# A change to a kernel

A Trainium2 kernel in raw Bass for eight cores. Each change is traced through the code before it is run; then its result is given, and at the end why.

## The inputs

The reference program's inputs, by name, type and shape, before any split over the cores:

~~~text
L0_attn_x: float32 [1, 8192, 2048]
L0_attn_Wq: float32 [2048, 2048]
L0_attn_Wk: float32 [512, 2048]
L0_attn_Wv: float32 [512, 2048]
L0_attn_Wo: float32 [2048, 2048]
L0_ffn_W_router: float32 [2048, 8]
L0_ffn_W_gate: float32 [2048, 5504]
L0_ffn_W_up: float32 [2048, 5504]
L0_ffn_W_down: float32 [5504, 2048]
L0_ffn_sA_gate: float32 [2048, 8]
L0_ffn_sB_gate: float32 [8, 5504]
L0_ffn_sA_up: float32 [2048, 8]
L0_ffn_sB_up: float32 [8, 5504]
L0_ffn_sA_down: float32 [5504, 8]
L0_ffn_sB_down: float32 [8, 2048]
L0_ffn_A_gate: float32 [8, 2048, 8]
L0_ffn_B_gate: float32 [8, 8, 5504]
L0_ffn_A_up: float32 [8, 2048, 8]
L0_ffn_B_up: float32 [8, 8, 5504]
L0_ffn_A_down: float32 [8, 5504, 8]
L0_ffn_B_down: float32 [8, 8, 2048]
L0_ffn_expert_bias: float32 [8]
~~~

## The kernel

This version passes the check below. Parts that the changes do not touch are left out, as marked.

~~~python
import math
import numpy as np
import ml_dtypes
from contextlib import ExitStack
import concourse.bass as bass
import concourse.mybir as mybir
from concourse.bass_utils import run_bass_kernel_spmd
F32 = mybir.dt.float32
BF16 = mybir.dt.bfloat16
AF = mybir.ActivationFunctionType
ALU = mybir.AluOpType
AX = mybir.AxisListType
BF = ml_dtypes.bfloat16
D = 2048
NT = 8192
NCORE = 8
TPC = NT // NCORE
NMY = TPC // 128
NALL = NT // 128
NH = 16
NKV = 4
HD = 128
KV = 512
DFF = 5504
NDFF = DFF // 128
T0 = 8
T1 = T0 + TPC // 128
NCB = D // 128
NG = NALL // 2
NU = 2 * NH
NQ = 4
NCH = 11
C_EPS_LN = 0
C_EPS_RMS = 1
C_QBIAS = 2
C_VNEPS = 4
RMS_EPS = float(np.finfo(np.float32).eps)
class Tally:
    def __init__(self):
        self.n = 0
    def up(self):
        self.n += 1
        return 1
def build():
    nc = bass.Bass("TRN2", target_bir_lowering=False, dynamic_dma_scratch_size=8192)
    x_my = nc.dram_tensor("x_my", [NT, D], F32, kind="ExternalInput").ap()
    wq_r = nc.dram_tensor("wq_r", [NH, 128, D], F32, kind="ExternalInput").ap()
    wk_r = nc.dram_tensor("wk_r", [NKV, 128, D], F32, kind="ExternalInput").ap()
    wvT = nc.dram_tensor("wvT", [D, KV], F32, kind="ExternalInput").ap()
    woT = nc.dram_tensor("woT", [D, D], F32, kind="ExternalInput").ap()
    wg_r = nc.dram_tensor("wg_r", [NDFF, 128, D], F32, kind="ExternalInput").ap()
    wu_r = nc.dram_tensor("wu_r", [NDFF, 128, D], F32, kind="ExternalInput").ap()
    wd = nc.dram_tensor("wd", [DFF, D], F32, kind="ExternalInput").ap()
    rup = nc.dram_tensor("rup", [D, 152], F32, kind="ExternalInput").ap()
    vbg = nc.dram_tensor("vbg", [72, DFF], F32, kind="ExternalInput").ap()
    vbu = nc.dram_tensor("vbu", [72, DFF], F32, kind="ExternalInput").ap()
    udn = nc.dram_tensor("udn", [DFF, 72], F32, kind="ExternalInput").ap()
    vbd = nc.dram_tensor("vbd", [72, D], F32, kind="ExternalInput").ap()
    ebias = nc.dram_tensor("ebias", [128, 8], F32, kind="ExternalInput").ap()
    eye = nc.dram_tensor("eye", [128, 128], BF16, kind="ExternalInput").ap()
    out = nc.dram_tensor("out", [TPC, D], F32, kind="ExternalOutput").ap()
    qtd = nc.dram_tensor("qtd", [128, NH * TPC], BF16, kind="Internal").ap()
    vnd = nc.dram_tensor("vnd", [128, NKV * TPC], BF16, kind="Internal").ap()
    dnd = [nc.dram_tensor(f"dnd{i}", [4, 512], F32, kind="Internal").ap() for i in range(2)]
    rdd = [nc.dram_tensor(f"rdd{i}", [1, 512], F32, kind="Internal").ap() for i in range(2)]
    ctx = ExitStack()
    def ps(st, name, shape, dt):
        return st.enter_context(nc.psum_tensor(name, shape, dt))
    def sem(name):
        return ctx.enter_context(nc.semaphore(name))
    def at(off, name, shape, dt):
        return nc.alloc_sbuf_tensor_at(name, shape, dt, offset=off)
    CONST0 = 8320
    R0 = CONST0 + 1792
# ... lines 75 to 82 left out
    nshift = at(CONST0 + 1344, "nshift", [128, 8], F32)
# ... lines 84 to 87 left out
    ln3 = [at(CONST0 + 1696 + 32 * i, f"ln3_{i}", [128, 8], F32) for i in range(2)]
# ... lines 89 to 99 left out
    KVp = KV_sb[:, :].rearrange("p (k w) -> p k w", k=2 * NKV)
    xown = lambda cb: KVp[:, cb // 4, 3072 + (cb % 4) * TPC: 3072 + (cb % 4 + 1) * TPC]
    wqb = lambda h: KVp[:, 4 + h % 8 // 2, 3072 + 2048 * (h % 2):3072 + 2048 * (h % 2 + 1)]
    xs = [at(KV0 + 16384 * (4 + i) + 6144, f"xs{i}", [128, D], F32) for i in range(2)]
    xbuf = lambda t: xs[t - 2] if t in (2, 3) else xa[t % 2]
    vnh = lambda t: KVp[:, t - T0, 2048:2560]
    vnT_own = KVp[:, :, 2560:3072]
    YT_sb = at(R0, "YT_sb", [128, NH * TPC], BF16)
    qth = [at(R0 + 32768 + 2048 * i, f"qth{i}", [128, TPC], BF16) for i in range(2)]
    vnT_sb = at(R0 + 36864, "vnT_sb", [128, NKV * TPC], BF16)
    P_sb = [at(R0 + 45056 + 3072 * i, f"P_sb{i}", [128, 1536], BF16) for i in range(8)]
    pacc_sb = at(R0 + 69632, "pacc_sb", [128, 1536], F32)
    phl_sb = at(R0 + 75776, "phl_sb", [128, 1024], BF16)
    yraw_sb = at(R0 + 77824, "yraw_sb", [128, 512], F32)
    dnc_sb = at(R0 + 79872, "dnc_sb", [128, 512], F32)
    rdn_sb = at(R0 + 81920, "rdn_sb", [128, 512], F32)
    dv_sb = at(R0 + 83968, "dv_sb", [128, 512], F32)
    yv_sb = at(R0 + 86016, "yv_sb", [128, 512], BF16)
    dred_sb = at(R0 + 87040, "dred_sb", [128, 16], F32)
    rc_sb = at(R0 + 87104, "rc_sb", [128, 8], F32)
    wo_sb = at(KV0, "wo_sb", [128, NCB * D], BF16)
    xa2 = [at(UP0 + 8192 * i, f"xa2_{i}", [128, D], F32) for i in range(2)]
    xn2b = at(UP0 + 16384, "xn2b", [128, D], BF16)
    xn2T = at(TOP0, "xn2T", [128, NCB * TPC], BF16)
    L0 = R0 + 32768
    vbg_sb = at(L0, "vbg_sb", [72, DFF], BF16)
    vbu_sb = at(L0 + 11008, "vbu_sb", [72, DFF], BF16)
    vbd_sb = at(L0 + 22016, "vbd_sb", [72, D], BF16)
    t2s_sb = at(L0 + 26112, "t2s_sb", [72, TPC], BF16)
    udn_sb = at(L0 + 28160, "udn_sb", [128, NDFF * 72], BF16)
    rup_sb = at(L0 + 34368, "rup_sb", [128, NCB * 152], BF16)
    tgu_sb = at(L0 + 39232, "tgu_sb", [72, 3 * TPC], BF16)
    tgu = [at(L0 + 45376 + 448 * i, f"tgu{i}", [128, 216], BF16) for i in range(2)]
    GAP0 = UP0 + 22528
    SM0 = GAP0 + 8192
    bst3 = at(SM0, "bst3", [128, NMY * 24], F32)
    r_ex = [at(SM0 + 768 + 224 * i, f"r_ex{i}", [128, 8], F32) for i in range(2)]
    r_sc = [at(SM0 + 800 + 224 * i, f"r_sc{i}", [128, 8], F32) for i in range(2)]
    r_bi = [at(SM0 + 832 + 224 * i, f"r_bi{i}", [128, 8], F32) for i in range(2)]
    r_mx = [at(SM0 + 864 + 224 * i, f"r_mx{i}", [128, 8], F32) for i in range(2)]
    r_sum = [at(SM0 + 896 + 224 * i, f"r_sum{i}", [128, 8], F32) for i in range(2)]
    r_w9 = [at(SM0 + 928 + 224 * i, f"r_w9{i}", [128, 16], F32) for i in range(2)]
    hid = at(KV0, "hid", [128, NDFF * TPC], BF16)
    WGU = [GAP0, R0, R0 + 8192, R0 + 16384]
    wg_sb = [at(a, f"wg_sb{i}", [128, D], BF16) for i, a in enumerate(WGU)]
    wu_sb = [at(a + 4096, f"wu_sb{i}", [128, D], BF16) for i, a in enumerate(WGU)]
    WDQ = [R0 + 24576, R0 + 28672] + [R0 + 4096 * i for i in range(6)] + [L0 + 4096 * i for i in range(5)]
    wdq_sb = [at(a, f"wdq_sb{i}", [128, 4 * 512], BF16) for i, a in enumerate(WDQ)]
    ffn_sb = xn2T
    x2r = [at(a, f"x2r{i}", [128, D], F32) for i, a in enumerate((L0 + 28160, L0 + 36352, GAP0))]
    aC = ExitStack()
    tp_ps = [ps(aC, f"tp_ps{i}", [128, 1024], BF16) for i in range(2)]
    kq_ps = [ps(aC, f"kq_ps{i}", [128, 512], F32) for i in range(3)]
    ssq_ps = ps(aC, "ssq_ps", [128, 512], F32)
    vnT_ps = ssq_ps[:, 0:256].bitcast(BF16)
    v_ps = [ps(aC, f"v_ps{i}", [128, KV], F32) for i in range(2)]
    aC.close()
    bC = ExitStack()
    S_ps = [ps(bC, f"S_ps{i}", [128, 1536], F32) for i in range(2)]
    yT_ps = ps(bC, "yT_ps", [128, 512], F32)
    dn_ps = ps(bC, "dn_ps", [128, 512], F32)
    bC.close()
    cw = ExitStack()
    cps = [ps(cw, f"cps{i}", [128, 512], F32) for i in range(6)]
    ctp = ps(cw, "ctp", [128, 1024], BF16)
    rps = ps(cw, "rps", [128, 152], F32)
    tgT_ps = ctp[0:72, 0:384]
    cw.close()
    d1P = ExitStack()
# ... lines 169 to 174 left out
    opb = [ps(d2P, f"opb{i}", [128, 512], F32) for i in range(NMY)]
    ops = [opb[i] for i in (6, 7, 2, 3, 0, 1, 4, 5)]
    eye_in, ebias_in, consts_set = sem("eye_in"), sem("ebias_in"), sem("consts_set")
    x_in = [sem(f"x_in{i}") for i in range(4)]
# ... lines 179 to 190 left out
    pv_done, y_done, yraw_done = sem("pv_done"), sem("y_done"), sem("yraw_done")
    pacc_done, phl_done, dnc_done, yv_done = sem("pacc_done"), sem("phl_done"), sem("dnc_done"), sem("yv_done")
    dnd_out, dred_in, rc_done, rdd_out, rdn_in = sem("dnd_out"), sem("dred_in"), sem("rc_done"), sem("rdd_out"), sem("rdn_in")
    dot_done, dot_read, corr_done = sem("dot_done"), sem("dot_read"), sem("corr_done")
    xr_in = [sem("xr_in0"), sem("xr_in1")]
    wo_in, wo_done = sem("wo_in"), sem("wo_done")
    c_var, c_rstd, x2c_done, x2_stored = sem("c_var"), sem("c_rstd"), sem("x2c_done"), sem("x2_stored")
    c2_var, c2_neg = sem("c2_var"), sem("c2_neg")
    xn2_done, x2tp_done, xn2T_done = sem("xn2_done"), sem("x2tp_done"), sem("xn2T_done")
    rup_in, lora_in = sem("rup_in"), sem("lora_in")
    r_mm, lex_done, tgu_done = sem("r_mm"), sem("lex_done"), sem("tgu_done")
    tgT_mm, tgT_done = sem("tgT_mm"), sem("tgT_done")
    wgu_in = [sem(f"wgu_in{i}") for i in range(4)]
    gu_done, silu_done, hid_done, t2_done = sem("gu_done"), sem("silu_done"), sem("hid_done"), sem("t2_done")
    t2s_done = sem("t2s_done")
    wd_in = [sem(f"wd_in{i}") for i in range(13)]
    dch_done, q_done, ffn_done, fst_done = sem("dch_done"), sem("q_done"), sem("ffn_done"), sem("fst_done")
    x2_in = [sem(f"x2_in{i}") for i in range(3)]
    d_var, d_neg, d_rstd, out_done, out_stored = sem("d_var"), sem("d_neg"), sem("d_rstd"), sem("out_done"), sem("out_stored")
    dve_seq = sem("dve_seq")
    act_seq = sem("act_seq")
    SEQ = [(n, nh) for nh in range(2) for n in range(3)] + [(n, nh) for n in range(3, NDFF) for nh in range(2)]
    LAST = {n: max(s for s, k in enumerate(SEQ) if k[0] == n) for n in range(NDFF)}
    NS = len(SEQ)
    NB = NALL // 4
    JOBS = [("k", b, j) for b in range(4) for j in range(NKV)] + [("q", hf, h) for h in range(NH) for hf in range(2)] \
        + [("k", b, j) for b in range(4, NB) for j in range(NKV)]
    JOB = {k: i for i, k in enumerate(JOBS)}
    Q0 = JOB["q", 0, 0]
    USES = []
    for b in range(NB):
        i = JOB["k", b, 0]
        if b == 2:
            USES += [("vn", 8), ("job", i), ("vn", 9), ("job", i + 1), ("vn", 10), ("job", i + 2)]
        elif b == 3:
            USES += [("job", JOB["k", 2, 3]), ("vn", 11), ("vn", 12), ("job", i), ("vn", 13), ("job", i + 1),
                     ("vn", 14), ("job", i + 2), ("job", i + 3)]
            USES += [("job", Q0 + k) for k in range(2 * NH - 1)]
        else:
            if b == 4:
                USES += [("job", i - 1), ("vn", 15)]
            USES += [("job", i + j) for j in range(NKV)]
    FREED = {k: i + 1 for i, k in enumerate(USES)}
    NKT = NU * NALL
    NX = (NKT + 2) // 3
    tiles = lambda X: range(3 * X, min(3 * X + 3, NKT))
    DVE_X, ROUNDS, DOTS = [], {}, {}
    LAST_X = [(NALL * u + NALL - 1) // 3 for u in range(NU)]
    for u in range(NU):
# ... lines 240 to 243 left out
        for lo, hi in ((xa_ - 1, inside[1]), (inside[5], inside[9]), (inside[13], inside[17]), (inside[18], end)):
            after = inside[3] if hi == inside[1] else hi
            ks = [T for X in range(max(lo, 0), hi + 1) if X not in DVE_X[u] for T in tiles(X) if T // NALL == u]
            ROUNDS[after] = (u, ks, hi == inside[1], hi == end)
        if u >= 1:
            DOTS[inside[1]] = u - 1
    NADD = len(DVE_X[0]) - 1
    assert sorted(T for u, ks, a, z in ROUNDS.values() for T in ks) == \
        [T for T in range(NKT) if T // 3 not in DVE_X[T // NALL]]
    ROUND_N = {X: i + 1 for i, X in enumerate(sorted(ROUNDS))}
    UNIT_R = [ROUND_N[LAST_X[u]] for u in range(NU)]
    SUMMED = {T // 3: ROUND_N[X] for X in sorted(ROUNDS) for T in ROUNDS[X][1]}
    ADDED = {X: NADD * u + max(k, 1) for u in range(NU) for k, X in enumerate(DVE_X[u])}
    USED = {X: X + 1 for X in range(NX)}
    Y_N = {u: i + 1 for i, u in enumerate(u for u in range(NU) if u % 3 != 2)}
    cat = lambda ap, c: ap.rearrange("p (c o) -> p c o", c=c)
    rows = lambda ap: ap.rearrange("(c p) o -> p c o", p=128)
    def sync(s):
        for t in range(NALL):
# ... lines 263 to 271 left out
            if t >= 4:
                s.wait_ge(xn_done, t - 1 if t >= 6 else t - 3)
            if t == 4:
                s.wait_ge(wk_in[0], 16)
# ... lines 276 to 297 left out
            s.wait_ge(rc_done, u + 1)
            s.dma_start(out=rdd[u % 2].rearrange("o (p c) -> p (o c)", c=4), in_=rc_sb[:, 4:8]).then_inc(rdd_out, 16)
            s.wait_ge(rdd_out, 16 * (u + 1))
            s.wait_ge(corr_done, u)
            s.dma_start(out=rdn_sb[:, :], in_=rdd[u % 2].broadcast_to([128, 512])).then_inc(rdn_in, 16)
        for t in range(NMY):
            b = t % 2
            s.wait_ge(x2c_done, 4 * (t + 1))
            s.dma_start(out=out[t * 128:(t + 1) * 128, :], in_=xa2[b][:, :]).then_inc(x2_stored, 16)
            if t + 2 < NMY:
                s.wait_ge(x2_stored, 16 * (t + 1))
                s.wait_ge(xn2_done, 2 * (t + 1))
                s.dma_start(out=xa2[b][:, :], in_=x_my[(T0 + t + 2) * 128:(T0 + t + 3) * 128, :]).then_inc(xr_in[b], 16)
        s.wait_ge(x2_stored, 16 * NMY)
        s.wait_ge(t2s_done, 1)
        s.wait_ge(gu_done, NS)
        for q in range(3):
            s.dma_start(out=x2r[q][:, :], in_=out[q * 128:(q + 1) * 128, :]).then_inc(x2_in[q], 16)
        for q in range(NMY):
            for hf in range(2):
                s.wait_ge(out_done, 2 * q + hf + 1)
                s.dma_start(out=out[q * 128:(q + 1) * 128, hf * 1024:(hf + 1) * 1024],
                            in_=x2r[q % 3][:, hf * 1024:(hf + 1) * 1024]).then_inc(out_stored, 16)
            if q + 3 < NMY:
                s.wait_ge(out_stored, 32 * (q + 1))
                s.dma_start(out=x2r[q % 3][:, :], in_=out[(q + 3) * 128:(q + 4) * 128, :]).then_inc(x2_in[q % 3], 16)
        s.wait_ge(out_stored, 32 * NMY)
    def gpsimd(g):
        for c in range(4):
            g.dma_start(out=cat(wv_sb[:, c * 4 * KV:(c + 1) * 4 * KV], 4), in_=rows(wvT)[:, 4 * c:4 * c + 4, :]).then_inc(wv_in[c], 16)
        for j in range(NKV):
            g.dma_start(out=wk_sb[:, j * D:(j + 1) * D], in_=wk_r[j]).then_inc(wk_in[j], 16)
        for h in range(NH):
            if h < 8:
                g.wait_ge(xn_done, 7 + h)
            else:
                g.wait_ge(kq_done, Q0 + 2 * (h - 8) + 2)
            g.dma_start(out=wqb(h), in_=wq_r[h]).then_inc(wq_in[h % 8], 16)
        for cb in range(NCB):
            g.wait_ge(dn_done, UNIT_R[15] + cb)
            g.dma_start(out=wo_sb[:, cb * D:(cb + 1) * D], in_=woT[cb * 128:(cb + 1) * 128, :]).then_inc(wo_in, 16)
        def gate_up(n):
            g.dma_start(out=cat(wg_sb[n % 4][:, :], NCB), in_=rows(wg_r[n])).then_inc(wgu_in[n % 4], 16)
            g.dma_start(out=cat(wu_sb[n % 4][:, :], NCB), in_=rows(wu_r[n])).then_inc(wgu_in[n % 4], 16)
        def down(n):
            j, ch = divmod(n, NCH)
            f0 = ch * 4
            nd = min(4, NDFF - f0)
            g.dma_start(out=cat(wdq_sb[n % 13][:, 0:nd * 512], nd),
                        in_=rows(wd[f0 * 128:(f0 + nd) * 128, j * 512:(j + 1) * 512])).then_inc(wd_in[n % 13], 16)
        g.wait_ge(dn_done, UNIT_R[23])
        gate_up(0)
        g.wait_ge(corr_done, NU)
        g.dma_start(out=cat(rup_sb[:, :], NCB), in_=rows(rup)).then_inc(rup_in, 16)
        g.dma_start(out=vbg_sb[:, :], in_=vbg).then_inc(lora_in, 16)
        g.dma_start(out=vbu_sb[:, :], in_=vbu).then_inc(lora_in, 16)
        g.dma_start(out=cat(udn_sb[:, :], NDFF), in_=rows(udn)).then_inc(lora_in, 16)
        g.dma_start(out=vbd_sb[:, :], in_=vbd).then_inc(lora_in, 16)
        g.wait_ge(wo_done, 4 * NMY)
        for n in range(1, 4):
            gate_up(n)
        for n in range(4, NDFF):
            if n == 8:
                down(0)
                down(1)
            g.wait_ge(gu_done, LAST[n - 4] + 1)
            gate_up(n)
        g.wait_ge(gu_done, NS)
        for n in range(2, 13):
            down(n)
        for n in range(13, NQ * NCH):
            g.wait_ge(dch_done, n - 12)
            down(n)
    def vector(v):
        dv = Tally()
        def x_stats(t):
            if t >= NALL:
                return
            st = lnA[t % 4]
            v.wait_ge(x_in[t % 4], 16 * (t // 4 + 1))
            for k in range(4):
                v.bn_stats(bst1[:, 6 * k:6 * k + 6], xbuf(t)[:, k * 512:(k + 1) * 512]).then_inc(dve_seq, dv.up())
            v.wait_ge(dve_seq, dv.n)
            v.bn_aggr(st[:, 0:2], bst1[:, :]).then_inc(a_var, 1)
            v.wait_ge(a_var, t + 1)
            v.tensor_scalar(st[:, 4:5], st[:, 0:1], -1.0, None, ALU.mult).then_inc(a_neg, 1)
        def xT_out(t):
            if t >= NALL:
                return
            b, k = divmod(t, 4)
            for r in range(2):
                v.wait_ge(xtr_done, 2 * t + r + 1)
                if T0 <= t < T1:
                    v.tensor_copy(KVp[:, 2 * r:2 * r + 2, 3072:7168].rearrange("p k (c q) -> p k c q", c=4)[:, :, :, (t - T0) * 128:(t - T0 + 1) * 128],
                                  tp_ps[r][:, :].rearrange("p (k c q) -> p k c q", k=2, c=4)).then_inc(xnT_done, 1)
                    continue
                if b == 1 or t >= T1 + 4:
                    v.wait_ge(v_done, t - 3)
                    v.wait_ge(kq_done, JOB["k", b - 1, NKV - 1] + 1)
                v.tensor_copy(cat(xnT_sb[:, :], NCB)[:, 8 * r:8 * r + 8, k * 128:(k + 1) * 128],
                              cat(tp_ps[r][:, :], 8)).then_inc(xnT_done, 1)
        def scale(i):
            kind, b, j = JOBS[i]
            v.wait_ge(rr_done, i + 1)
            if kind == "k":
                if b == T1 // 4 + 1:
                    v.wait_ge(vn_stored, 16)
                dst = KVh[:, j, b * 512:(b + 1) * 512]
            else:
                k = i - Q0
                if k >= 2:
                    v.wait_ge(q_stored[k % 2], 16 * (k // 2))
                dst = qst[k % 2][:, :]
            v.tensor_tensor(dst, kq_ps[i % 3][:, :], rr_sb[:, :], ALU.mult).then_inc(ssq_free, 1)
        def vn_scale(t):
            v.wait_ge(vsq_done, t - T0 + 1)
            v.tensor_reduce(rv4[t % 2][:, :], cat(qst[t % 2][:, :], NKV), AX.X, ALU.add).then_inc(vred_done, 1)
            v.wait_ge(rv_done, t - T0 + 1)
            r = rv4[t % 2][:, :].rearrange("p (h o) -> p h o", o=1).broadcast_to([128, NKV, 128])
            v.tensor_tensor(cat(vnh(t), NKV), cat(v_ps[t % 2][:, :], NKV), r, ALU.mult).then_inc(vnh_done, 1)
        def vnT_out(t):
            v.wait_ge(vnt_done, t - T0 + 1)
            dst = vnT_own.rearrange("p (j b) q -> p j b q", b=2)[:, :, (t - T0) // 4, (t % 4) * 128:(t % 4 + 1) * 128]
            v.tensor_copy(dst, cat(vnT_ps, NKV)).then_inc(ssq_free, 1)
        v.memset(consts_sb[:, :], 0.0).then_inc(dve_seq, dv.up())
        v.wait_ge(dve_seq, dv.n)
        v.memset(consts_sb[:, C_EPS_LN:C_EPS_LN + 1], 1e-5)
# ... lines 425 to 497 left out
        def vn_of(u):
            h, qb = divmod(u, 2)
            return vnT_sb[:, (h // NKV) * TPC + qb * 512: (h // NKV) * TPC + (qb + 1) * 512]
        def unit_end(u):
# ... lines 502 to 510 left out
            v.wait_ge(yraw_done, u + 1)
            v.tensor_tensor(yv_sb[:, :], yraw_sb[:, :], vn_of(u), ALU.mult).then_inc(yv_done, 1)
            v.wait_ge(dot_done, u + 1)
            v.tensor_tensor(dv_sb[:, :], dn_ps[:, :], vn_of(u), ALU.mult).then_inc(dot_read, 1)
            v.wait_ge(dot_read, u + 1)
            v.tensor_tensor(yraw_sb[:, :], yraw_sb[:, :], dv_sb[:, :], ALU.subtract).then_inc(dve_seq, dv.up())
        def inverse(u):
            v.wait_ge(dred_in, 16 * (u + 1))
            v.tensor_reduce(rc_sb[:, 0:4], dred_sb[:, :].rearrange("p (r c) -> p c r", r=4), AX.X, ALU.add).then_inc(dve_seq, dv.up())
            v.wait_ge(dve_seq, dv.n)
            v.reciprocal(rc_sb[:, 4:8], rc_sb[:, 0:4]).then_inc(rc_done, 1)
        def divide(u):
            h, qb = divmod(u, 2)
            v.wait_ge(rdn_in, 16 * (u + 1))
            v.wait_ge(dve_seq, dv.n)
            v.tensor_tensor(YT_sb[:, h * TPC + qb * 512: h * TPC + (qb + 1) * 512], yraw_sb[:, :], rdn_sb[:, :],
                            ALU.mult).then_inc(corr_done, 1)
        for u in range(NU):
            if u >= 1:
                unit_end(u - 1)
            for k, X in enumerate(DVE_X[u]):
                v.wait_ge(e_done, X + 1)
                P = P_sb[X % 8]
                if k == 0:
                    P0 = P
                elif k == 1:
                    v.tensor_tensor(pacc_sb[:, :], P0[:, :], P[:, :], ALU.add).then_inc(pacc_done, 1)
                else:
                    v.wait_ge(pacc_done, NADD * u + k - 1)
                    v.tensor_tensor(pacc_sb[:, :], P[:, :], pacc_sb[:, :], ALU.add).then_inc(pacc_done, 1)
                if k == 2 and u >= 1:
                    inverse(u - 1)
# ... lines 543 to 545 left out
            for k in range(1, 3):
                v.tensor_tensor(pacc_sb[:, 0:512], pacc_sb[:, 0:512], pacc_sb[:, k * 512:(k + 1) * 512], ALU.add).then_inc(dve_seq, dv.up())
                v.wait_ge(dve_seq, dv.n)
            v.tensor_copy(phl_sb[:, 0:512], pacc_sb[:, 0:512]).then_inc(dve_seq, dv.up())
            v.wait_ge(dve_seq, dv.n)
            v.tensor_tensor(phl_sb[:, 512:1024], pacc_sb[:, 0:512], phl_sb[:, 0:512], ALU.subtract).then_inc(phl_done, 1)
# ... lines 552 to 554 left out
        def router(t):
# ... lines 556 to 560 left out
            v.wait_ge(lex_done, t + 1)
            v.tensor_scalar(r_sc[b][:, :], r_ex[b][:, :], 1.0, None, ALU.add).then_inc(dve_seq, dv.up())
            v.wait_ge(dve_seq, dv.n)
            v.reciprocal(r_sc[b][:, :], r_sc[b][:, :]).then_inc(dve_seq, dv.up())
            v.wait_ge(dve_seq, dv.n)
            v.tensor_tensor(r_bi[b][:, :], r_sc[b][:, :], ebias_sb[:, :], ALU.add).then_inc(dve_seq, dv.up())
            v.wait_ge(dve_seq, dv.n)
            v.max(r_mx[b][:, :], r_bi[b][:, :]).then_inc(dve_seq, dv.up())
            v.wait_ge(dve_seq, dv.n)
            v.scalar_tensor_tensor(r_bi[b][:, :], r_bi[b][:, :], r_mx[b][:, 1:2], r_sc[b][:, :],
                                   ALU.is_ge, ALU.mult).then_inc(dve_seq, dv.up())
            v.wait_ge(dve_seq, dv.n)
            v.tensor_reduce(r_sum[b][:, 0:1], r_bi[b][:, :], AX.X, ALU.add).then_inc(dve_seq, dv.up())
            v.wait_ge(dve_seq, dv.n)
            v.tensor_scalar(r_sum[b][:, 1:2], r_sum[b][:, 0:1], 1e-8, None, ALU.add).then_inc(dve_seq, dv.up())
            v.wait_ge(dve_seq, dv.n)
            v.reciprocal(r_sum[b][:, 2:3], r_sum[b][:, 1:2]).then_inc(dve_seq, dv.up())
            v.wait_ge(dve_seq, dv.n)
            v.tensor_scalar(r_w9[b][:, 1:9], r_bi[b][:, :], r_sum[b][:, 2:3], 0.125, ALU.mult, ALU.mult).then_inc(dve_seq, dv.up())
            v.wait_ge(dve_seq, dv.n)
            if t >= 2:
                v.wait_ge(tgT_mm, t - 1)
            w9 = r_w9[b][:, 0:9].rearrange("p (u e r) -> p u e r", u=1, r=1)
            v.tensor_tensor(tgu[b][:, 0:144].rearrange("p (u e r) -> p u e r", u=2, r=8),
                            rps[:, 8:152].rearrange("p (u e r) -> p u e r", u=2, r=8),
                            w9.broadcast_to([128, 2, 9, 8]), ALU.mult)
            v.tensor_copy(tgu[b][:, 144:216].rearrange("p (u e r) -> p u e r", u=1, r=8),
                          w9.broadcast_to([128, 1, 9, 8])).then_inc(tgu_done, 1)
        for t in range(NMY):
            b = t % 2
            for oc in range(4):
                v.wait_ge(wo_done, 4 * t + oc + 1)
                v.bn_stats(bst1[:, 6 * oc:6 * oc + 6], cps[(4 * t + oc) % 6][:, :]).then_inc(dve_seq, dv.up())
                if oc == 0 and t >= 2:
                    router(t - 2)
            v.wait_ge(dve_seq, dv.n)
            v.bn_aggr(ln1[b][:, 0:2], bst1[:, :]).then_inc(c_var, 1)
            v.wait_ge(c_rstd, t + 1)
            v.wait_ge(xr_in[b], 16 * (t // 2 + 1))
            def residual(oc):
                x2 = xa2[b][:, oc * 512:(oc + 1) * 512]
                v.scalar_tensor_tensor(x2, cps[(4 * t + oc) % 6][:, :], ln1[b][:, 3:4], x2, ALU.mult, ALU.add).then_inc(x2c_done, 1)
            def stats(oc):
                v.wait_ge(x2c_done, 4 * t + oc + 1)
                v.bn_stats(bst2[:, 6 * oc:6 * oc + 6], xa2[b][:, oc * 512:(oc + 1) * 512]).then_inc(dve_seq, dv.up())
            residual(0)
            residual(1)
# ... lines 608 to 611 left out
            stats(2)
            stats(3)
            v.wait_ge(dve_seq, dv.n)
            v.bn_aggr(ln2[b][:, 0:2], bst2[:, :]).then_inc(c2_var, 1)
            v.wait_ge(c2_var, t + 1)
            v.tensor_scalar(ln2[b][:, 4:5], ln2[b][:, 0:1], -1.0, None, ALU.mult).then_inc(c2_neg, 1)
            v.scalar_tensor_tensor(nshift[:, t:t + 1], ln1[b][:, 0:1], -1.0, ln1[b][:, 3:4], ALU.mult, ALU.mult)
        for i, (n, nh) in enumerate(SEQ):
            if i == 0:
                router(NMY - 2)
            if i == 2:
                router(NMY - 1)
            v.wait_ge(silu_done, i + 1)
            h = hid[:, n * TPC + nh * 512: n * TPC + (nh + 1) * 512]
            v.tensor_tensor(h, h, ups[i % 2][:, :], ALU.mult).then_inc(hid_done, 1)
        v.wait_ge(t2_done, 1)
        v.wait_ge(tgT_done, NMY)
        v.tensor_tensor(t2s_sb[:, :], t2_ps[:, :], tgu_sb[:, 2 * TPC:3 * TPC], ALU.mult).then_inc(t2s_done, 1)
        for j in range(NQ):
            for q in range(NMY):
                b = q % 2
                v.wait_ge(ffn_done, j * NMY + q + 1)
                v.bn_stats(bst3[:, q * 24 + 6 * j:q * 24 + 6 * j + 6],
                           ffn_sb[:, q * D + j * 512: q * D + (j + 1) * 512]).then_inc(fst_done, 1)
                if j == NQ - 1:
                    v.wait_ge(fst_done, j * NMY + q + 1)
                    v.bn_aggr(ln3[b][:, 0:2], bst3[:, q * 24:(q + 1) * 24]).then_inc(d_var, 1)
                    v.wait_ge(d_var, q + 1)
                    v.tensor_scalar(ln3[b][:, 4:5], ln3[b][:, 0:1], -1.0, None, ALU.mult).then_inc(d_neg, 1)
                    v.wait_ge(x2_in[q % 3], 16 * (q // 3 + 1))
                    v.wait_ge(d_rstd, q + 1)
                    for hf in range(2):
                        x2 = x2r[q % 3][:, hf * 1024:(hf + 1) * 1024]
                        v.tensor_scalar(x2, x2, 1.0, ln3[b][:, 5:6], ALU.mult, ALU.add).then_inc(dve_seq, dv.up())
                        v.wait_ge(dve_seq, dv.n)
                        v.scalar_tensor_tensor(x2, ffn_sb[:, q * D + hf * 1024: q * D + (hf + 1) * 1024], ln3[b][:, 3:4],
                                               x2, ALU.mult, ALU.add).then_inc(out_done, 1)
    def scalar(a):
        ac = Tally()
        def rstd(dst, src, tmp, scale, eps):
            a.activation(tmp, src, AF.Ln, scale=scale, bias=eps).then_inc(act_seq, ac.up())
            a.wait_ge(act_seq, ac.n)
            return a.activation(dst, tmp, AF.Exp, scale=-0.5)
        ln_eps = consts_sb[:, C_EPS_LN:C_EPS_LN + 1]
        rms_eps = consts_sb[:, C_EPS_RMS:C_EPS_RMS + 1]
        def x_norm(t):
            if t >= NALL:
                return
            st = lnA[t % 4]
            a.wait_ge(a_var, t + 1)
            rstd(st[:, 3:4], st[:, 1:2], st[:, 2:3], 1.0, ln_eps).then_inc(act_seq, ac.up())
            a.wait_ge(a_neg, t + 1)
            a.wait_ge(act_seq, ac.n)
            a.activation(st[:, 5:6], st[:, 4:5], AF.Copy, scale=st[:, 3:4]).then_inc(act_seq, ac.up())
            a.wait_ge(act_seq, ac.n)
            if t >= 2:
                a.wait_ge(xtr_done, 2 * (t - 1))
            a.activation(xn[t % 2][:, :], xbuf(t)[:, :], AF.Identity, scale=st[:, 3:4], bias=st[:, 5:6]).then_inc(xn_done, 1)
        def v_out(t):
            a.wait_ge(v_done, t + 1)
            if T0 <= t < T1:
                a.activation(qst[t % 2][:, :], v_ps[t % 2][:, :], AF.Square).then_inc(vsq_done, 1)
            elif T1 <= t < T1 + 4:
                a.wait_ge(vnt_done, NMY)
            elif T1 + 4 <= t < T1 + 8:
                a.wait_ge(vn_stored, 16)
            a.activation(KVh[:, :, NT + t * 128:NT + (t + 1) * 128], cat(v_ps[t % 2][:, :], NKV), AF.Copy).then_inc(vev_done, 1)
        def v_norm(t):
            a.wait_ge(vred_done, t - T0 + 1)
            rstd(rv4[t % 2][:, :], rv4[t % 2][:, :], rv4[t % 2][:, :], 1.0, consts_sb[:, C_VNEPS:C_VNEPS + 1]).then_inc(rv_done, 1)
        def square(i):
            a.wait_ge(kq_done, i + 1)
            if i >= 2:
                a.wait_ge(ssq_done, i - 1)
            a.activation(sq_sb[i % 2][:, :], kq_ps[i % 3][:, :], AF.Square).then_inc(sq_done, 1)
        def root(i):
            a.wait_ge(ssq_done, i + 1)
            a.activation(ssq_ps[:, :], ssq_ps[:, :], AF.Ln, scale=1.0 / HD, bias=rms_eps).then_inc(act_seq, ac.up())
            a.wait_ge(act_seq, ac.n)
            if JOBS[i][0] == "q":
                a.activation(rr_sb[:, :], ssq_ps[:, :], AF.Exp, scale=-0.5, bias=consts_sb[:, C_QBIAS:C_QBIAS + 1]).then_inc(rr_done, 1)
            else:
                a.activation(rr_sb[:, :], ssq_ps[:, :], AF.Exp, scale=-0.5).then_inc(rr_done, 1)
        a.dma_start(out=eye_sb[:, :], in_=eye).then_inc(eye_in, 16)
        a.dma_start(out=ebias_sb[:, :], in_=ebias).then_inc(ebias_in, 16)
# ... lines 697 to 768 left out
        def router_exp(t):
            a.wait_ge(r_mm, t + 1)
            if t >= 2:
                a.wait_ge(tgu_done, t - 1)
            a.activation(r_ex[t % 2][:, :], rps[:, 0:8], AF.Exp, scale=-1.0).then_inc(lex_done, 1)
        def factors_out(t):
            a.wait_ge(tgT_mm, t + 1)
            a.activation(cat(tgu_sb[:, :], 3)[:, :, t * 128:(t + 1) * 128], cat(tgT_ps, 3), AF.Copy).then_inc(tgT_done, 1)
        def xn2T_out(t, r):
            a.wait_ge(x2tp_done, 2 * t + r + 1)
            a.activation(cat(xn2T[:, :], NCB)[:, r * 8:(r + 1) * 8, t * 128:(t + 1) * 128], cat(ctp[:, :], 8),
                         AF.Copy).then_inc(xn2T_done, 1)
        for t in range(NMY):
            b = t % 2
# ... lines 783 to 789 left out
            a.wait_ge(c_var, t + 1)
            rstd(ln1[b][:, 3:4], ln1[b][:, 1:2], ln1[b][:, 2:3], 1.0, ln_eps).then_inc(c_rstd, 1)
            a.wait_ge(c2_var, t + 1)
            rstd(ln2[b][:, 3:4], ln2[b][:, 1:2], ln2[b][:, 2:3], 1.0, ln_eps).then_inc(act_seq, ac.up())
            a.wait_ge(c2_neg, t + 1)
            a.wait_ge(act_seq, ac.n)
            a.activation(ln2[b][:, 5:6], ln2[b][:, 4:5], AF.Copy, scale=ln2[b][:, 3:4]).then_inc(act_seq, ac.up())
            a.wait_ge(act_seq, ac.n)
            if t >= 1:
                a.wait_ge(x2tp_done, 2 * t)
            for hf in range(2):
                a.activation(xn2b[:, hf * 1024:(hf + 1) * 1024], xa2[b][:, hf * 1024:(hf + 1) * 1024], AF.Identity,
                             scale=ln2[b][:, 3:4], bias=ln2[b][:, 5:6]).then_inc(xn2_done, 1)
        for i, (n, nh) in enumerate(SEQ):
            if i == 0:
                router_exp(NMY - 2)
                factors_out(NMY - 3)
            if i == 1:
                xn2T_out(NMY - 1, 0)
            if i == 2:
                xn2T_out(NMY - 1, 1)
                router_exp(NMY - 1)
                factors_out(NMY - 2)
            if i == 3:
                factors_out(NMY - 1)
            a.wait_ge(gu_done, i + 1)
            if n == 32 and nh == 0:
                a.wait_ge(x2_stored, 16 * NMY)
            a.activation(hid[:, n * TPC + nh * 512: n * TPC + (nh + 1) * 512], gps[i % 2][:, :], AF.Silu).then_inc(silu_done, 1)
        for j in range(NQ):
            for q in range(NMY):
                a.wait_ge(q_done, j * NMY + q + 1)
                a.activation(ffn_sb[:, q * D + j * 512: q * D + (j + 1) * 512], ops[q][:, :], AF.Copy).then_inc(ffn_done, 1)
                if j == NQ - 1:
                    b = q % 2
                    a.wait_ge(d_var, q + 1)
                    if q >= 2:
                        a.wait_ge(out_done, 2 * (q - 1))
                    rstd(ln3[b][:, 3:4], ln3[b][:, 1:2], ln3[b][:, 2:3], 1.0, ln_eps).then_inc(act_seq, ac.up())
                    a.wait_ge(d_neg, q + 1)
                    a.wait_ge(act_seq, ac.n)
                    a.activation(ln3[b][:, 5:6], ln3[b][:, 4:5], AF.Identity, scale=ln3[b][:, 3:4],
                                 bias=nshift[:, q:q + 1]).then_inc(d_rstd, 1)
    def tensor(te):
        def x_transposes(t):
            if t >= NALL:
                return
            te.wait_ge(xn_done, t + 1)
            for r in range(2):
                if t >= 1:
                    te.wait_ge(xnT_done, 2 * (t - 1) + r + 1)
                for j in range(8):
                    c = r * 8 + j
                    mm = te.transpose(tp_ps[r][:, j * 128:(j + 1) * 128], xn[t % 2][:, c * 128:(c + 1) * 128], eye_sb[:, :])
                mm.then_inc(xtr_done, 1)
        def v_mm(t):
            if t >= 2:
                te.wait_ge(vev_done, t - 1)
            if T0 + 2 <= t < T1 + 2:
                te.wait_ge(vnh_done, t - 1 - T0)
            for cb in range(NCB):
# ... lines 851 to 854 left out
                if T0 <= t < T1:
                    lhs = xown(cb)[:, (t - T0) * 128:(t - T0 + 1) * 128]
                else:
                    lhs = xnT_sb[:, cb * 512 + (t % 4) * 128: cb * 512 + (t % 4 + 1) * 128]
                mm = te.matmul(v_ps[t % 2][:, :], lhs, wv_sb[:, cb * KV:(cb + 1) * KV], start=(cb == 0), stop=(cb == NCB - 1))
            mm.then_inc(v_done, 1)
        def vn_transposes(t):
            te.wait_ge(vnh_done, t - T0 + 1)
            if FREED["vn", t] >= 2:
                te.wait_ge(ssq_free, FREED["vn", t] - 1)
            for j in range(NKV):
                mm = te.transpose(vnT_ps[:, j * 128:(j + 1) * 128], vnh(t)[:, j * 128:(j + 1) * 128], eye_sb[:, :])
            mm.then_inc(vnt_done, 1)
# ... lines 868 to 885 left out
        def squares_sum(i):
            te.wait_ge(sq_done, i + 1)
            if FREED["job", i] >= 2:
                te.wait_ge(ssq_free, FREED["job", i] - 1)
            te.matmul(ssq_ps[:, :], ones_sb[:, :], sq_sb[i % 2][:, :], start=True, stop=True).then_inc(ssq_done, 1)
# ... lines 891 to 980 left out
        def dots(u):
            te.wait_ge(yv_done, u + 1)
            te.wait_ge(dnc_done, u + 1)
            te.matmul(dn_ps[:, :], ones_sb[:, :], yv_sb[:, :], start=True, stop=True).then_inc(dot_done, 1)
        late = None
        for i in range(NX + 2):
# ... lines 987 to 1004 left out
            X = i - 2
# ... lines 1006 to 1019 left out
        def x2_transposes(t, r):
            te.wait_ge(xn2_done, 2 * t + r + 1)
            if t + r >= 1:
                te.wait_ge(xn2T_done, 2 * t + r)
            if r == 0 and t >= 2:
                te.wait_ge(tgT_done, t - 1)
            for j in range(8):
                c = r * 8 + j
                mm = te.transpose(ctp[:, j * 128:(j + 1) * 128], xn2b[:, c * 128:(c + 1) * 128], eye_sb[:, :])
            mm.then_inc(x2tp_done, 1)
        def router_mm(t):
            te.wait_ge(rup_in, 16)
            te.wait_ge(xn2T_done, 2 * t + 2)
            if t >= 1:
                te.wait_ge(tgu_done, t)
            for cb in range(NCB):
                mm = te.matmul(rps[:, :], xn2T[:, cb * TPC + t * 128: cb * TPC + (t + 1) * 128],
                               rup_sb[:, cb * 152:(cb + 1) * 152], start=(cb == 0), stop=(cb == NCB - 1))
            mm.then_inc(r_mm, 1)
        def factors_T(t):
            te.wait_ge(tgu_done, t + 1)
            if t >= 1:
                te.wait_ge(tgT_done, t)
            for k in range(3):
                mm = te.transpose(tgT_ps[:, k * 128:(k + 1) * 128], tgu[t % 2][:, k * 72:(k + 1) * 72], eye_sb[:, :])
            mm.then_inc(tgT_mm, 1)
# ... lines 1046 to 1067 left out
        def t2_mm(i):
            n, nh = SEQ[i]
            te.wait_ge(hid_done, i + 1)
            return te.matmul(t2_ps[:, nh * 512:(nh + 1) * 512], udn_sb[:, n * 72:(n + 1) * 72],
                             hid[:, n * TPC + nh * 512: n * TPC + (nh + 1) * 512], start=(n == 0), stop=(n == NDFF - 1))
# ... lines 1073 to 1108 left out
        def down_mm(n, q):
            ch = n % NCH
            for dd in range(min(4, NDFF - ch * 4)):
                f = ch * 4 + dd
                mm = te.matmul(ops[q][:, :], hid[:, f * TPC + q * 128: f * TPC + (q + 1) * 128],
                               wdq_sb[n % 13][:, dd * 512:(dd + 1) * 512], start=(f == 0), stop=False)
            return mm
        def down_lora(j, q):
            te.matmul(ops[q][:, :], t2s_sb[:, q * 128:(q + 1) * 128], vbd_sb[:, j * 512:(j + 1) * 512],
                      start=False, stop=True).then_inc(q_done, 1)
        for j in range(NQ - 1):
            for ch in range(NCH):
                n = j * NCH + ch
                te.wait_ge(wd_in[n % 13], 16 * (n // 13 + 1))
                for q in range(NMY):
# ... lines 1124 to 1127 left out
                    if ch == 0 and j >= 1:
                        te.wait_ge(ffn_done, (j - 1) * NMY + q + 1)
                    mm = down_mm(n, q)
                    if ch == NCH - 1:
# ... lines 1132 to 1134 left out
        for q in range(NMY):
            te.wait_ge(ffn_done, (j - 1) * NMY + q + 1)
            for ch in range(NCH):
                n = j * NCH + ch
# ... lines 1139 to 1187 left out
def kernel(**inputs):
    in_maps = prep_inputs(inputs)
    nc = build()
    res = run_bass_kernel_spmd(nc, in_maps, core_ids=list(range(NCORE)))
    out = np.concatenate([np.asarray(r["out"]) for r in res.results], axis=0)
    return out.reshape(1, NT, D).astype(np.float32)
~~~

## The check

Each version is built for the chip and then run in the instruction-level simulator with its race detector on. The run must end, and the outputs must be finite and agree with the reference within bounds. A version can fail by a data race, a semaphore race, a deadlock, NaN or inf, wrong values, a read of memory that it has not written, or a refusal by the build. The simulator fills memory that was never written with NaN and refuses most reads of bytes that still belong to an earlier tile.

## Change 1, to the kernel above

~~~diff
--- before.py
+++ after.py
@@ -140,13 +140,14 @@
     r_sum = [at(SM0 + 896 + 224 * i, f"r_sum{i}", [128, 8], F32) for i in range(2)]
     r_w9 = [at(SM0 + 928 + 224 * i, f"r_w9{i}", [128, 16], F32) for i in range(2)]
     hid = at(KV0, "hid", [128, NDFF * TPC], BF16)
-    WGU = [GAP0, R0, R0 + 8192, R0 + 16384]
+    WGU = [GAP0, R0 + 79488, R0, R0 + 8192]
     wg_sb = [at(a, f"wg_sb{i}", [128, D], BF16) for i, a in enumerate(WGU)]
     wu_sb = [at(a + 4096, f"wu_sb{i}", [128, D], BF16) for i, a in enumerate(WGU)]
     WDQ = [R0 + 24576, R0 + 28672] + [R0 + 4096 * i for i in range(6)] + [L0 + 4096 * i for i in range(5)]
     wdq_sb = [at(a, f"wdq_sb{i}", [128, 4 * 512], BF16) for i, a in enumerate(WDQ)]
     ffn_sb = xn2T
     x2r = [at(a, f"x2r{i}", [128, D], F32) for i, a in enumerate((L0 + 28160, L0 + 36352, GAP0))]
+    scd = at(R0 + 79488, "scd", [128, 3 * 512], F32)
     aC = ExitStack()
     tp_ps = [ps(aC, f"tp_ps{i}", [128, 1024], BF16) for i in range(2)]
     kq_ps = [ps(aC, f"kq_ps{i}", [128, 512], F32) for i in range(3)]
@@ -206,7 +207,9 @@
     wd_in = [sem(f"wd_in{i}") for i in range(13)]
     dch_done, q_done, ffn_done, fst_done = sem("dch_done"), sem("q_done"), sem("ffn_done"), sem("fst_done")
     x2_in = [sem(f"x2_in{i}") for i in range(3)]
-    d_var, d_neg, d_rstd, out_done, out_stored = sem("d_var"), sem("d_neg"), sem("d_rstd"), sem("out_done"), sem("out_stored")
+    d_var, d_rstd, out_done, out_stored = sem("d_var"), sem("d_rstd"), sem("out_done"), sem("out_stored")
+    d_shift = sem("d_shift")
+    scaled_done, outg_done, outg_stored = sem("scaled_done"), sem("outg_done"), sem("outg_stored")
     dve_seq = sem("dve_seq")
     act_seq = sem("act_seq")
     SEQ = [(n, nh) for nh in range(2) for n in range(3)] + [(n, nh) for n in range(3, NDFF) for nh in range(2)]
@@ -313,7 +316,7 @@
         s.wait_ge(gu_done, NS)
         for q in range(3):
             s.dma_start(out=x2r[q][:, :], in_=out[q * 128:(q + 1) * 128, :]).then_inc(x2_in[q], 16)
-        for q in range(NMY):
+        for q in range(NMY - 1):
             for hf in range(2):
                 s.wait_ge(out_done, 2 * q + hf + 1)
                 s.dma_start(out=out[q * 128:(q + 1) * 128, hf * 1024:(hf + 1) * 1024],
@@ -321,7 +324,13 @@
             if q + 3 < NMY:
                 s.wait_ge(out_stored, 32 * (q + 1))
                 s.dma_start(out=x2r[q % 3][:, :], in_=out[(q + 3) * 128:(q + 4) * 128, :]).then_inc(x2_in[q % 3], 16)
-        s.wait_ge(out_stored, 32 * NMY)
+        q = NMY - 1
+        for n, c in enumerate((3, 1, 2)):
+            s.wait_ge(out_done, 2 * q + n + 1)
+            s.dma_start(out=out[q * 128:(q + 1) * 128, c * 512:(c + 1) * 512],
+                        in_=x2r[q % 3][:, c * 512:(c + 1) * 512]).then_inc(out_stored, 16)
+        s.wait_ge(out_stored, 32 * q + 48)
+        s.wait_ge(outg_stored, 16)
     def gpsimd(g):
         for c in range(4):
             g.dma_start(out=cat(wv_sb[:, c * 4 * KV:(c + 1) * 4 * KV], 4), in_=rows(wvT)[:, 4 * c:4 * c + 4, :]).then_inc(wv_in[c], 16)
@@ -353,8 +362,9 @@
         g.dma_start(out=vbu_sb[:, :], in_=vbu).then_inc(lora_in, 16)
         g.dma_start(out=cat(udn_sb[:, :], NDFF), in_=rows(udn)).then_inc(lora_in, 16)
         g.dma_start(out=vbd_sb[:, :], in_=vbd).then_inc(lora_in, 16)
+        gate_up(1)
         g.wait_ge(wo_done, 4 * NMY)
-        for n in range(1, 4):
+        for n in range(2, 4):
             gate_up(n)
         for n in range(4, NDFF):
             if n == 8:
@@ -368,6 +378,17 @@
         for n in range(13, NQ * NCH):
             g.wait_ge(dch_done, n - 12)
             down(n)
+        for q in range(NMY):
+            b = q % 2
+            g.wait_ge(d_var, q + 1)
+            if q >= 2:
+                g.wait_ge(out_done, 2 * (q - 1))
+            g.tensor_scalar(ln3[b][:, 3:4], ln3[b][:, 1:2], 1e-5, -0.5, ALU.add, ALU.pow).then_inc(d_rstd, 1)
+        q = NMY - 1
+        x2 = x2r[q % 3][:, 0:512]
+        g.wait_ge(x2_in[q % 3], 16 * (q // 3 + 1))
+        g.wait_ge(scaled_done, 1)
+        g.tensor_tensor(x2, x2, scd[:, 0:512], ALU.add).then_inc(outg_done, 1)
     def vector(v):
         dv = Tally()
         def x_stats(t):
@@ -627,25 +648,48 @@
         v.wait_ge(t2_done, 1)
         v.wait_ge(tgT_done, NMY)
         v.tensor_tensor(t2s_sb[:, :], t2_ps[:, :], tgu_sb[:, 2 * TPC:3 * TPC], ALU.mult).then_inc(t2s_done, 1)
-        for j in range(NQ):
+        for j in range(NQ - 1):
             for q in range(NMY):
-                b = q % 2
                 v.wait_ge(ffn_done, j * NMY + q + 1)
                 v.bn_stats(bst3[:, q * 24 + 6 * j:q * 24 + 6 * j + 6],
                            ffn_sb[:, q * D + j * 512: q * D + (j + 1) * 512]).then_inc(fst_done, 1)
-                if j == NQ - 1:
-                    v.wait_ge(fst_done, j * NMY + q + 1)
-                    v.bn_aggr(ln3[b][:, 0:2], bst3[:, q * 24:(q + 1) * 24]).then_inc(d_var, 1)
-                    v.wait_ge(d_var, q + 1)
-                    v.tensor_scalar(ln3[b][:, 4:5], ln3[b][:, 0:1], -1.0, None, ALU.mult).then_inc(d_neg, 1)
-                    v.wait_ge(x2_in[q % 3], 16 * (q // 3 + 1))
-                    v.wait_ge(d_rstd, q + 1)
-                    for hf in range(2):
-                        x2 = x2r[q % 3][:, hf * 1024:(hf + 1) * 1024]
-                        v.tensor_scalar(x2, x2, 1.0, ln3[b][:, 5:6], ALU.mult, ALU.add).then_inc(dve_seq, dv.up())
-                        v.wait_ge(dve_seq, dv.n)
-                        v.scalar_tensor_tensor(x2, ffn_sb[:, q * D + hf * 1024: q * D + (hf + 1) * 1024], ln3[b][:, 3:4],
-                                               x2, ALU.mult, ALU.add).then_inc(out_done, 1)
+        def shift_scale(q, src):
+            b = q % 2
+            v.bn_stats(bst3[:, q * 24 + 18:q * 24 + 24], src).then_inc(fst_done, 1)
+            v.wait_ge(fst_done, (NQ - 1) * NMY + q + 1)
+            v.bn_aggr(ln3[b][:, 0:2], bst3[:, q * 24:(q + 1) * 24]).then_inc(d_var, 1)
+            v.wait_ge(d_var, q + 1)
+            v.tensor_scalar(ln3[b][:, 4:5], ln3[b][:, 0:1], -1.0, None, ALU.mult).then_inc(dve_seq, dv.up())
+            v.wait_ge(dve_seq, dv.n)
+            v.wait_ge(d_rstd, q + 1)
+            return v.scalar_tensor_tensor(ln3[b][:, 5:6], ln3[b][:, 4:5], ln3[b][:, 3:4], nshift[:, q:q + 1], ALU.mult, ALU.add)
+        for q in range(NMY - 1):
+            b = q % 2
+            v.wait_ge(q_done, (NQ - 1) * NMY + q + 1)
+            shift_scale(q, ops[q][:, :]).then_inc(dve_seq, dv.up())
+            v.wait_ge(x2_in[q % 3], 16 * (q // 3 + 1))
+            v.wait_ge(dve_seq, dv.n)
+            v.wait_ge(ffn_done, (NQ - 1) * NMY + q + 1)
+            for hf in range(2):
+                x2 = x2r[q % 3][:, hf * 1024:(hf + 1) * 1024]
+                v.tensor_scalar(x2, x2, 1.0, ln3[b][:, 5:6], ALU.mult, ALU.add).then_inc(dve_seq, dv.up())
+                v.wait_ge(dve_seq, dv.n)
+                v.scalar_tensor_tensor(x2, ffn_sb[:, q * D + hf * 1024: q * D + (hf + 1) * 1024], ln3[b][:, 3:4],
+                                       x2, ALU.mult, ALU.add).then_inc(out_done, 1)
+        q = NMY - 1
+        b = q % 2
+        x2q = lambda c: x2r[q % 3][:, c * 512:(c + 1) * 512]
+        v.wait_ge(q_done, NQ * NMY)
+        shift_scale(q, ops[q][:, :]).then_inc(d_shift, 1)
+        v.wait_ge(x2_in[q % 3], 16 * (q // 3 + 1))
+        v.wait_ge(d_shift, 1)
+        v.tensor_scalar(x2q(3), x2q(3), 1.0, ln3[b][:, 5:6], ALU.mult, ALU.add).then_inc(dve_seq, dv.up())
+        v.wait_ge(dve_seq, dv.n)
+        v.scalar_tensor_tensor(x2q(3), ops[q][:, :], ln3[b][:, 3:4], x2q(3),
+                               ALU.mult, ALU.add).then_inc(out_done, 1)
+        for c in range(1, 3):
+            v.wait_ge(scaled_done, c + 1)
+            v.tensor_tensor(x2q(c), x2q(c), scd[:, c * 512:(c + 1) * 512], ALU.add).then_inc(out_done, 1)
     def scalar(a):
         ac = Tally()
         def rstd(dst, src, tmp, scale, eps):
@@ -818,18 +862,21 @@
             a.activation(hid[:, n * TPC + nh * 512: n * TPC + (nh + 1) * 512], gps[i % 2][:, :], AF.Silu).then_inc(silu_done, 1)
         for j in range(NQ):
             for q in range(NMY):
-                a.wait_ge(q_done, j * NMY + q + 1)
+                if j == NQ - 1:
+                    if q == NMY - 1:
+                        break
+                    a.wait_ge(fst_done, j * NMY + q + 1)
+                else:
+                    a.wait_ge(q_done, j * NMY + q + 1)
                 a.activation(ffn_sb[:, q * D + j * 512: q * D + (j + 1) * 512], ops[q][:, :], AF.Copy).then_inc(ffn_done, 1)
-                if j == NQ - 1:
-                    b = q % 2
-                    a.wait_ge(d_var, q + 1)
-                    if q >= 2:
-                        a.wait_ge(out_done, 2 * (q - 1))
-                    rstd(ln3[b][:, 3:4], ln3[b][:, 1:2], ln3[b][:, 2:3], 1.0, ln_eps).then_inc(act_seq, ac.up())
-                    a.wait_ge(d_neg, q + 1)
-                    a.wait_ge(act_seq, ac.n)
-                    a.activation(ln3[b][:, 5:6], ln3[b][:, 4:5], AF.Identity, scale=ln3[b][:, 3:4],
-                                 bias=nshift[:, q:q + 1]).then_inc(d_rstd, 1)
+        q = NMY - 1
+        b = q % 2
+        a.wait_ge(d_shift, 1)
+        for c in range(3):
+            a.activation(scd[:, c * 512:(c + 1) * 512], ffn_sb[:, q * D + c * 512: q * D + (c + 1) * 512], AF.Identity,
+                         scale=ln3[b][:, 3:4], bias=ln3[b][:, 5:6]).then_inc(scaled_done, 1)
+        a.wait_ge(outg_done, 1)
+        a.dma_start(out=out[q * 128:(q + 1) * 128, 0:512], in_=x2r[q % 3][:, 0:512]).then_inc(outg_stored, 16)
     def tensor(te):
         def x_transposes(t):
             if t >= NALL:
~~~

### Trace

1. Hunks in the diff's order.
- `WGU`: gate/up slots 1 to 3 move to R0+79488, R0 and R0+8192. `scd` is new at R0+79488, F32, 6144 bytes.
- Semaphores: `d_neg` goes; `d_shift`, `scaled_done`, `outg_done`, `outg_stored` come.
- `sync`: the store loop covers q=0..6; q=7 is stored as 512-column pieces 3, 1, 2, with new final waits.
- `gpsimd`: `gate_up(1)` is issued before the `wo_done` wait. A rstd loop on `ln3` columns 1 and 3 and one add into `x2r[1]` columns 0:512 are appended.
- `vector`: the last-quarter statistics read `ops[q]`; it computes `ln3` column 5; q=7 is handled apart.
- `scalar`: the j=3 copies wait on `fst_done`, q=7 is skipped, then three activations into `scd` and a DMA.

2. Placement of slot 1. `wg_sb1` covers R0+79488..83584 and `wu_sb1` R0+83584..87680. With L0=R0+32768, `tgu[1]` starts at R0+78592 and takes 432 bytes, ending at R0+79024, below the slot. `x2r[1]` ends at R0+77312. The highest WDQ slot ends at R0+53248. The old tenants placed on the printed lines are `yraw_sb` (to 79872), `dnc_sb`, `rdn_sb`, `dv_sb`, `yv_sb`, `dred_sb` and `rc_sb` (to 87136). The definition of KV0 is left out, so whether it lies at or above R0+87680 stays open. The slot's end is 544 bytes above the old last tenant's end, and the chosen start leaves 464 bytes free below it, which fits a slot aligned to its upper end; that is only an indication.

3. Can `gate_up(1)` overwrite live attention data? It follows `g.wait_ge(corr_done, NU)`. The last `divide` reads `yraw_sb` and `rdn_sb` and increments `corr_done` to 32. Before it, the Vector engine waited `dot_done` (the reader of `yv_sb`), used `dv_sb`, and waited `rdn_in`, which follows `rdd_out` (the reader of `rc_sb`). `dred_sb` was read by `inverse` before `rc_done`. The reader of `dnc_sb` toward `dnd` lies in left-out sync lines, upstream of `dred_in`. The printed readers are closed by `corr_done`.

4. Slots 2 and 3 lie at R0..R0+16384, inside `YT_sb` (R0..R0+32768). `gate_up(2)` and `gate_up(3)` still follow `g.wait_ge(wo_done, 4 * NMY)`. For n=5 the queue waits `gu_done >= LAST[1] + 1` before reusing slot 1. The per-slot order of `wgu_in[n % 4]` is unchanged: n=1 is the first pair on `wgu_in[1]`. The down slots over R0..R0+24576 are issued after `gu_done, NS`.

5. `scd` over `wg_sb1`/`wu_sb1`: the last tenant is n=41. The Scalar engine waited every `gu_done` value up to NS in the SiLU loop, so the weight reads are complete before it writes `scd`.

6. Does the Pool loop ever start? The last `down(43)` waits `dch_done >= 31`. The j=0..2 phases hold 33 chunks, so the queue does not depend on the last phase; the increment itself is in left-out lines. Trips: q=0 waits `d_var` 1 and gives `d_rstd` 1. q=2 waits `d_var` 3 and `out_done` 2. q=7 waits `d_var` 8 and `out_done` 12. Vector has completed 12 halves (q=0..5) before it reaches `d_var` 7, so there is no cycle. Operands are [128,1] F32 in SBUF with two immediates, no PSUM; the Trainium skill does not list which ALU operations Pool takes, so `pow` stays a small doubt. The value (var+1e-5)^-0.5 matches the former Ln/Exp pair.

7. `ln3` reuse with b=q%2. At q, `bn_aggr` rewrites columns 0:2: column 1 was last read by Pool for q-2, and Vector waited `d_rstd` q-1 there; column 0 was last read by Vector's own `tensor_scalar` into column 4, which `v.wait_ge(dve_seq, dv.n)` closes. Column 3 for q-2 is read by the output operations, closed by `out_done 2*(q-1)`. Column 4 is written, then `v.wait_ge(dve_seq, dv.n)` precedes its read. Column 5 is written with `then_inc(dve_seq, dv.up())` and waited before `tensor_scalar`. The skill page "VectorE: DVE Perf Modes" warns that the drain does not protect a same-engine read of a fresh scalar; each such read has its wait. `nshift` was written a phase earlier, with many later Vector completions waited since.

8. PSUM sharing. `bn_stats` reads `ops[q]` after `q_done` 24+q+1. The Scalar copy reads the same bank only after `fst_done` 24+q+1, which sits on that `bn_stats`. The PSUM page makes even two readers of one bank collide. Here q=0 gives 25, q=3 gives 28 and q=6 gives 31; the 24 increments of j=0..2 come first. Vector does not touch `ops[q]` again for q<7. For q=7 Scalar breaks out, and only Vector reads `ops[7]`. The tensor engine works on other banks, since the eight `opb` tiles fill eight banks.

9. `ffn_done` reaches 24+7=31. Does anything wait for 32? Vector waits up to 31, and the printed tensor waits reach (j-1)*8+8=24 with j=3. The final reads of `ffn_sb` pieces 0..2 for q=7 follow `d_shift`, after Vector had waited `ffn_done` 24. `ffn_sb` piece 3 of q=7 is never written and never read: `c` runs over 0..2 and piece 3 comes from `ops[7]`.

10. Tail counts. `out_done` is 14 after q=6, then 15 for piece 3, 16 for piece 1, 17 for piece 2. Sync waits 2*7+n+1 = 15, 16, 17 and stores (3, 1, 2), which matches. `out_stored` is 7*32+3*16=272, and the wait is 32*7+48=272. `scaled_done` 1 feeds Pool's piece 0; 2 and 3 feed Vector's pieces 1 and 2.

11. `x2r[7 % 3]` is `x2r[1]`, loaded for q=1, 4, 7, so `x2_in[1]` is 48. Both Vector and Pool wait 16*(7//3+1)=48. Pool writes columns 0:512, Vector the other three pieces, so they are disjoint. The Scalar DMA of 0:512 waits `outg_done`, and sync waits `outg_stored` 16. The DRAM row read by the load completed before any of these stores.

12. Arithmetic for q=7: pieces 0..2 are x2 + (ffn*rstd + shift); piece 3 is (x2+shift) + ops*rstd. Shift is -mean*rstd + nshift, as before. The fourth `bst3` record comes from fp32 PSUM instead of the bf16 copy, a rounding difference. The one PSUM input in the fused operation is legal.

13. Removed waits: `d_neg` had one waiter, also removed. The `d_rstd` increments moved wholly to Pool, one per q, total 8, and only Vector waits.

14. Nothing found fails on the printed lines. The riskiest new access is the Scalar copy of `ops[q]` beside Vector's statistics on the same bank, closed by `a.wait_ge(fst_done, j * NMY + q + 1)`. Remaining doubt rests on the unseen KV0 bound and Pool's `pow`. The forecast is a pass.

Verdict before the run: it passes the check (chance of passing: 86 in 100).

### Result

The version was refused by the build.

~~~text
AssertionError: tensor_scalar on nc.gpsimd: op0=add and op1=pow must each be one of bypass, add, subtract, mult, max, min, is_equal, is_gt, is_ge, is_le, is_lt, the Pool engine's TENSOR_SCALAR op set (neuron-cc: NCC_IXCG966 "Instruction engine check failed (Pool)"; a bit-vector op pair is a Vector-engine-only form there, NCC_IBIR766). not_equal and the bit-vector ops run on nc.vector.tensor_scalar; divide, pow, mod and abs_max on neither engine's tensor_scalar
  line 1237, in kernel: nc = build()
  line 1192, in build: block.gpsimd(gpsimd)
  line 386, in gpsimd: g.tensor_scalar(ln3[b][:, 3:4], ln3[b][:, 1:2], 1e-5, -0.5, ALU.add, ALU.pow).then_inc(d_rstd, 1)
~~~

## Trying a fix

Step 6 left `pow` on Pool as "a small doubt"; the message decides it. In the new Pool loop, `g.tensor_scalar(ln3[b][:, 3:4], ln3[b][:, 1:2], 1e-5, -0.5, ALU.add, ALU.pow)` has op1=pow, outside the set for `nc.gpsimd` and, by the same message, refused on Vector too. The repair needs another source for `d_rstd`: Scalar's `rstd`.

~~~diff
--- before.py
+++ after.py
@@ -379,10 +379,4 @@
             g.wait_ge(dch_done, n - 12)
             down(n)
-        for q in range(NMY):
-            b = q % 2
-            g.wait_ge(d_var, q + 1)
-            if q >= 2:
-                g.wait_ge(out_done, 2 * (q - 1))
-            g.tensor_scalar(ln3[b][:, 3:4], ln3[b][:, 1:2], 1e-5, -0.5, ALU.add, ALU.pow).then_inc(d_rstd, 1)
         q = NMY - 1
         x2 = x2r[q % 3][:, 0:512]
@@ -861,4 +855,10 @@
                 a.wait_ge(x2_stored, 16 * NMY)
             a.activation(hid[:, n * TPC + nh * 512: n * TPC + (nh + 1) * 512], gps[i % 2][:, :], AF.Silu).then_inc(silu_done, 1)
+        def tail_rstd(q):
+            b = q % 2
+            a.wait_ge(d_var, q + 1)
+            if q >= 2:
+                a.wait_ge(out_done, 2 * (q - 1))
+            rstd(ln3[b][:, 3:4], ln3[b][:, 1:2], ln3[b][:, 2:3], 1.0, ln_eps).then_inc(d_rstd, 1)
         for j in range(NQ):
             for q in range(NMY):
@@ -870,6 +870,9 @@
                     a.wait_ge(q_done, j * NMY + q + 1)
                 a.activation(ffn_sb[:, q * D + j * 512: q * D + (j + 1) * 512], ops[q][:, :], AF.Copy).then_inc(ffn_done, 1)
+                if j == NQ - 1:
+                    tail_rstd(q)
         q = NMY - 1
         b = q % 2
+        tail_rstd(q)
         a.wait_ge(d_shift, 1)
         for c in range(3):
~~~

No `pow` remains, and Pool keeps its add. Scalar gives `d_rstd` seven times in the loop and once before `d_shift`, eight in all. For q=7 it needs `d_var` 8 and `out_done` 12, both given before Vector waits `d_rstd` 8, so no cycle arises. The `out_done` wait also covers columns 2 and 3 of `ln3`. The refusal hid the new tail and the moved slots from the simulator; the unprinted KV0 bound is the main risk. Chance of passing: 87 in 100.

The patched version passed the check.

The run confirms that, with the Pool loop gone and `tail_rstd` on the Scalar engine, the version builds and passes; it was not run on a chip. The patch cures the fault. It gives up the part of the change that formed rstd on Pool, so the Scalar engine again does the `AF.Ln` and `AF.Exp` pair between its copies. Pool keeps its add, and the moved slots and split tail stay.

## Why change 1 failed

The rule that decides the case comes from the message: both ops of a `tensor_scalar` must belong to the op set of the engine that issues it, whatever the operands' shape, dtype or memory. Before the change the value was formed by `rstd(...)`, two activations on the Scalar engine, so no ALU power was asked for. The one other Pool computation that the change brought, a `tensor_tensor` with `ALU.add`, stays in the patched version.

On a chip. The build refuses this version, so no program exists and nothing reaches a chip.

The trace in hindsight. Step 6 went wrong. It reached the right instruction, found its operands to be [128,1] F32 in SBUF, and then let the operation go as "a small doubt". Step 14 repeated the doubt and still forecast a pass at 86. Not having found the set of operations was treated as near permission, and the arithmetic equality noted in step 6 says nothing about legality.

The printed code gave a warning. No other printed instruction uses `ALU.pow`, and every other printed power of -0.5 goes through `AF.Ln` and `AF.Exp`, in `rstd` or in `root`. The diff replaced exactly such a pair by one `tensor_scalar` with a new ALU operation, on another engine. That pointed to the doubt as the main risk, though the exact set of operations is taken here from the message.

Step 14 also misranked the risks. It put first the `ops[q]` copy, which `fst_done` closes and which the patched version keeps. Steps 8, 10 and 11, on that copy, the tail counts and the `x2r[1]` pieces, hold.

To carry over. When a change moves arithmetic to another engine with an ALU operation used nowhere else in the kernel, check that the engine's instruction form accepts each of its ops, since operand shape, dtype and memory do not settle it. For `pow`, `tensor_scalar` is refused on both the Pool and the Vector engine.
